# A change to a kernel

A Trainium2 kernel in raw Bass. Each change is traced through the code before it is run; then its result is given, and at the end why.

## The inputs

The reference program's inputs, by name, type and shape:

~~~text
x: float32 [4, 512, 512]
ctx_2048: float32 [4, 64, 512]
mask_BxSxS2_ff0: float32 [4, 512, 64]
g_xattn: float32 [2]
g_ffn: float32 [2]
L0_xattn_wq: float32 [512, 2048]
L0_xattn_wk: float32 [512, 512]
L0_xattn_wv: float32 [512, 512]
L0_xattn_wo: float32 [2048, 512]
L0_xattn_wk_ctx: float32 [512, 512]
L0_xattn_wv_ctx: float32 [512, 512]
L0_xattn_q_norm_w: float32 [128]
L0_xattn_k_norm_w: float32 [128]
L0_ffn_gate_w: float32 [16, 512]
L0_ffn_w_gate: float32 [16, 512, 352]
L0_ffn_w_up: float32 [16, 512, 352]
L0_ffn_w_down: float32 [16, 352, 512]
L0_ffn_sw_gate: float32 [512, 704]
L0_ffn_sw_up: float32 [512, 704]
L0_ffn_sw_down: float32 [704, 512]
L1_xattn_wq: float32 [512, 512]
L1_xattn_bq: float32 [512]
L1_xattn_wk: float32 [512, 512]
L1_xattn_bk: float32 [512]
L1_xattn_wv: float32 [512, 512]
L1_xattn_bv: float32 [512]
L1_xattn_wo: float32 [512, 512]
L1_xattn_bo: float32 [512]
L1_ffn_w1: float32 [2048, 512]
L1_ffn_g1: float32 [512]
L1_ffn_w2: float32 [2048, 512]
L1_ffn_g2: float32 [512]
L1_ffn_w3: float32 [512, 2048]
L1_ffn_g3: float32 [2048]
~~~

## The kernel

This version passes the check below. Parts that the changes do not touch are left out, as marked.

~~~python
from contextlib import ExitStack
import numpy as np
import concourse.bass as bass
from concourse import mybir
F32 = mybir.dt.float32
F32R = mybir.dt.float32r
BF16 = mybir.dt.bfloat16
F16 = mybir.dt.float16
I32 = mybir.dt.int32
ALU = mybir.AluOpType
ACT = mybir.ActivationFunctionType
AX = mybir.AxisListType
P = 128
B = 4
L = 512
D = 512
KD = D // P
NT = B * L // P
BT = L // P
T = 64
HD = 128
KVH = 4
GH = 4
KEYS = T + L
E = 16
TOPK = 4
I = 352
IS = 704
CAP = 256
# ... lines 30 to 42 left out
        self.eng, self.sem, self.before, self.count = eng, sem, 0, 0
    def base(self, before):
        self.before, self.count = before, 0
# ... lines 46 to 50 left out
class Scope:
    def __init__(self, nc, ctx, stage):
        self.nc, self.ctx, self.stage, self.sems = nc, ctx, stage, []
# ... lines 54 to 57 left out
    def sb(self, name, shape, dt=F32):
        return self.ctx.enter_context(self.nc.sbuf_tensor(f"{self.stage}_{name}", shape, dt))
    def ps(self, name, shape, dt=F32):
        return self.ctx.enter_context(self.nc.psum_tensor(f"{self.stage}_{name}", shape, dt))
    def sem(self, name):
        self.sems.append(self.nc.alloc_semaphore(f"{self.stage}_{name}"))
        return self.sems[-1]
def hold(eng):
    eng.nop(nofuse=True)
def mm3(pe, out, lhs_hi, lhs_lo, rhs_hi, rhs_lo, first, last):
    pe.matmul(out, lhs_hi, rhs_lo, start=first, stop=False)
    pe.matmul(out, lhs_lo, rhs_hi, start=False, stop=False)
    return pe.matmul(out, lhs_hi, rhs_hi, start=False, stop=last)
def attention0_stage(nc, x, ident, tri, gates, xT, xh, xl, next_weights, next_loaded, xn_dram, x_in, ctx_in, wq_in, wk_in, wv_in, wo_in, wkc_in, wvc_in, qw_in, kw_in, g_xattn, g_ffn,
# ... lines 72 to 170 left out
    with ExitStack() as ctx:
        s_ = Scope(nc, ctx, "a0")
        raw = s_.sb("raw", [P, KD, 512])
# ... lines 174 to 199 left out
        ssc, msc, src = (s_.sb(n, [P, 2, KVH]) for n in ("ssc", "msc", "src"))
# ... lines 201 to 219 left out
        S = s_.ps("S", [P, 4, 512])
        TR = s_.ps("TR", [P, 2, 512])
# ... lines 222 to 250 left out
        SPLIT = KEYS // 2
        def pair(t, h):
            at = 0 if keys(t) <= 512 else 512 - SPLIT
            return S[:, 2 * (h % 2):2 * (h % 2) + 2].rearrange("p a n -> p (a n)")[:, at:at + keys(t)]
        def tok(t):
# ... lines 256 to 258 left out
        def rows(kt):
            return T if kt == 0 else P
        with nc.Block() as block:
            @block.sync
            def _(sp):
                def load_pair(g, dst, first_in, second_in, sem):
                    for a, src in enumerate((first_in, second_in)):
                        sp.dma_start(dst[:, :, a], src[:, bass.ds(g * HD, HD)].rearrange("(k p) n -> p k n", p=P)).then_inc(sem, 16)
                def load_q(g):
                    sp.dma_start(raw[:], wq_in[:, bass.ds(g * GH * HD, GH * HD)].rearrange("(k p) n -> p k n", p=P)).then_inc(raw_loaded, 16)
                def load_o(g):
                    sp.dma_start(raw[:], wo_in[bass.ds(g * GH * HD, GH * HD), :].rearrange("(k p) n -> p k n", p=P)).then_inc(raw_loaded, 16)
# ... lines 271 to 292 left out
                sp.dma_start(ident[:], consts["ident"]).then_inc(ident_loaded, 16)
# ... lines 294 to 325 left out
                for s in range(SLOTS):
# ... lines 327 to 346 left out
                    for i in range(3):
# ... lines 348 to 352 left out
                        if (s, i) in TERNS:
                            n = TERNS[s, i]
                            sp.wait_ge(piece_used, PIECES + n + 1)
                            store_tern(n)
# ... lines 357 to 365 stand in the diff
                        sp.wait_ge(total_stored, 16)
                        sp.dma_start(pw[:, 0, 0:3 * P], total_dram.rearrange("p j -> (p j)").partition_broadcast(P)).then_inc(total_loaded, 16)
                        sp.wait_ge(mean_ready, 1)
                        load_piece(PIECES)
# ... lines 370 to 379 left out
            def _(act):
                act.wait_ge(ident_loaded, 16)
                act.activation(ident_b[:], ident[:], ACT.Copy).then_inc(half_ready, 1)
                def do(name, i, s, m):
                    if name == "z":
                        act.wait_ge(ctx_turned, i + 1)
                        act.activation(ctxT[i], TR[:, TR_USE["Z", i, 0][0]].rearrange("p (k t) -> p k t", k=KD),
                                       ACT.Copy).then_inc(ctx_copied, 1)
                    if name == "r" and s < SLOTS and row(s, 5, i) is not None:
                        t = row(s, 5, i)
                        act.wait_ge(xn_turned, t + 1)
                        act.activation(xT[:, :, tok(t)], TR[:, TR_USE["R", t, 0][0]].rearrange("p (k t) -> p k t", k=KD),
                                       ACT.Copy).then_inc(xT_ready, 1)
                    if name == "u" and (s == BEGIN or s % PERIOD == PERIOD - 3):
                        t = 0 if s == BEGIN else s + 3
                        if live(t, 0):
                            act.wait_ge(wkv_loaded, 32 * (t // PERIOD + 1))
                            until(act, kv_full, tile, t - 1, m)
                            act.activation(wkvh[:], wkv.rearrange("p k a n -> p k (a n)"), ACT.Copy).then_inc(kvh_ready, 1)
# ... lines 399 to 403 left out
                    if name == "h":
                        act.wait_ge(ck_turned, i + 1)
                        act.activation(kcT[:, i], TR[:, TR_USE["H", i, 0][0]].rearrange("p (h n) -> p h n", h=KVH), ACT.Copy).then_inc(ck_copied, 1)
                    if name == "d":
                        act.wait_ge(cv_full, i + 1)
                        act.activation(vc[:, i], A[:, A_USE["G", i, 0][0]], ACT.Copy).then_inc(cv_copied, 1)
# ... lines 410 to 412 left out
                    if name == "L" and s == SLOTS:
                        act.wait_ge(xT_ready, PERIOD + BT)
                        for k in (0, 2):
                            act.activation(xh[:, k:k + 2], xT[:, k:k + 2, 0:L], ACT.Copy).then_inc(xh_ready, 1)
                    if name == "w" and (s == BEGIN or s % PERIOD in (1, PERIOD - 2)):
                        part = 1 if s % PERIOD == 1 else 0
                        t = 0 if s == BEGIN else s + (2, -1)[part]
                        if live(t, 0):
                            until(act, raw_loaded, loads(part), t, m)
                            until(act, (q_full, wo_full)[part], (tile, opened)[part], t - 1, m)
                            for k in range(KD):
                                act.activation(whi[:, part, k], raw[:, k], ACT.Copy).then_inc(whi_ready, 1)
# ... lines 425 to 428 left out
                    if name == "x" and live(s, 3):
# ... lines 430 to 433 left out
                        act.activation(xch[:, t % 2], xT[:, :, tok(t)], ACT.Copy).then_inc(xhi_ready, 1)
# ... lines 435 to 446 left out
                    if name == "g" and live(s, -1):
                        t = s - 1
                        until(act, p_turned, turn(i), t, m)
                        act.activation(pT[0:rows(i), i % 2], TR[0:rows(i), TR_USE["P", t, i][0]], ACT.Copy).then_inc(pT_ready, 1)
                    if name == "o" and live(s, -1):
                        t = s - 1
                        until(act, o_full, tile, t, m)
                        act.activation(oth[:], A[:, A_USE["V", t, 0][0]], ACT.Copy).then_inc(o_hi, 1)
                    if name == "k" and live(s, 1):
                        t = s + 1
                        until(act, k_turned, tile, t, m)
                        act.activation(kT[:, par(t), key_cols(t)], TR[:, TR_USE["K", t, 0][0], 0:P], ACT.Copy).then_inc(kT_ready, 1)
                    if name == "t" and live(s, 1):
                        t = s + 1
                        until(act, q_turned, tile, t, m)
                        act.activation(qT[:, t % 2], TR[:, TR_USE["T", t, 0][0]], ACT.Copy).then_inc(qT_ready, 1)
                    if name == "v" and live(s, 2):
# ... lines 464 to 468 left out
                        act.activation(vf[:, par(t), 1 + t % BT], bank[:, HD:2 * HD], ACT.Copy).then_inc(kv_act, 1)
# ... lines 470 to 478 left out
            def _(ve):
                ve.memset(mhalf[:], -0.5).then_inc(tab_ready, 1)
                ve.memset(heps[:], HD * 1e-6).then_inc(tab_ready, 1)
                def do(name, i, s, m):
# ... lines 483 to 494 left out
                    if name == "X" and row(s, 5, i) is not None:
# ... lines 496 to 502 left out
                        ve.tensor_scalar(xn[:, u], x[:, t % PERIOD], mv[:, u, 0:1], rstd[:, u:u + 1], ALU.subtract, ALU.mult).then_inc(xn_ready, 1)
                    if name == "r":
# ... lines 505 to 507 left out
                        ve.tensor_copy(xT[:, :, tok(t)], S[:, i].rearrange("p (k t) -> p k t", k=KD)).then_inc(xT_ready, 1)
                    if name == "L" and s == SLOTS + 1:
                        for n, k in enumerate((0, 2)):
                            ve.wait_ge(xh_ready, n + 1)
                            ve.tensor_tensor(xl[:, k:k + 2], xT[:, k:k + 2, 0:L], xh[:, k:k + 2].bitcast(F32), ALU.subtract).then_inc(xl_ready, 1)
# ... lines 513 to 516 left out
                    if name == "u":
                        ve.wait_ge(kvh_ready, 1)
                        ve.tensor_tensor(wkvl[:], wkv.rearrange("p k a n -> p k (a n)"), wkvh[:].bitcast(F32), ALU.subtract).then_inc(kvl_ready, 1)
# ... lines 520 to 550 left out
                    if name == "j" and (s, i) in TERNS:
# ... lines 552 to 559 left out
                        ve.scalar_tensor_tensor(tern[:, u], pw[:, u], thr[:, j:j + 1], below, ALU.is_gt, ALU.subtract).then_inc(piece_used, 1)
# ... lines 561 to 600 left out
            def _(pool):
                pool.wait_ge(tab_ready, 2)
                def do(name, i, s, m):
# ... lines 604 to 607 left out
                    if name == "w" and (s == BEGIN or s % PERIOD in (1, PERIOD - 2)):
                        part = 1 if s % PERIOD == 1 else 0
                        t = 0 if s == BEGIN else s + (2, -1)[part]
                        if live(t, 0):
                            for k in range(KD):
                                until(pool, whi_ready, chunk(part, k), t, m)
                                pool.tensor_tensor(wlo[:, part, k], raw[:, k], whi[:, part, k].bitcast(F32),
                                                   ALU.subtract).then_inc(wlo_ready, 1)
                    if name == "x" and live(s, 3):
                        t = s + 3
                        until(pool, xhi_ready, tile, t, m)
                        pool.tensor_tensor(xcl[:, t % 2], xT[:, :, tok(t)], xch[:, t % 2].bitcast(F32), ALU.subtract).then_inc(xlo_ready, 1)
# ... lines 620 to 636 left out
                    if name == "u" and s % PERIOD == PERIOD - 3:
                        t = s + 3
                        if live(t, 0):
                            pool.wait_ge(kvh_ready, t // PERIOD + 1)
                            pool.tensor_tensor(wkvl[:], wkv.rearrange("p k a n -> p k (a n)"), wkvh[:].bitcast(F32), ALU.subtract).then_inc(kvl_ready, 1)
                    if name == "c":
# ... lines 643 to 645 left out
                        pool.tensor_tensor(src[:, i], msc[:, i], mhalf[:, 0:KVH], ALU.pow).then_inc(ck_rs, 1)
                        pool.wait_ge(ck_done, i + 1)
                        pool.wait_ge(ck_rs, i + 1)
                        pool.tensor_tensor(kc[:, i], kc[:, i], src[:, i].unsqueeze(2).broadcast_to([P, KVH, HD]), ALU.mult).then_inc(ck_ready, 1)
                walk(pool, POOL_ORDER, do)
            @block.tensor
            def _(pe):
# ... lines 653 to 665 left out
                        sem, count = {"P": (pT_ready, turn(before[2])), "T": (qT_ready, tile), "K": (kT_ready, tile),
                                      "Z": (ctx_copied, tile), "R": (xT_ready, tile), "H": (ck_copied, tile)}[before[0]]
                        until(pe, sem, count, before[1], m)
                    return TR[:, bank]
                def do(name, i, s, m):
# ... lines 671 to 711 left out
                    if name == "S":
# ... lines 713 to 720 left out
                        pieces = [(0, nk)] if nk <= 512 else [(0, SPLIT), (SPLIT, nk)]
# ... lines 722 to 724 left out
                    if name == "W":
# ... lines 726 to 730 left out
                        bank, hq = A[:, A_USE["W", t, 0][0]], slice(i * P, (i + 1) * P)
                        last = mm3(pe, bank, oth[:, hq], otl[:, hq], whi[:, 1, i], wlo[:, 1, i], i == 0, i == GH - 1)
                        if i == GH - 1:
                            last.then_inc(wo_full, 1)
                    if name == "k":
# ... lines 736 to 741 left out
                        for k in (2 * i, 2 * i + 1):
                            last = mm3(pe, bank, xch[:, t % 2, k], xcl[:, t % 2, k], wkvh[:, k], wkvl[:, k], k == 0, k == KD - 1)
                        if i == 1:
                            last.then_inc(kv_full, 1)
                    if name == "q":
# ... lines 747 to 750 left out
                        last = mm3(pe, A[:, A_USE["q", t, 0][0]], xch[:, t % 2, i], xcl[:, t % 2, i], whi[:, 0, i], wlo[:, 0, i],
# ... lines 752 to 754 left out
                    if name == "P":
# ... lines 756 to 761 left out
                        for h in range(GH):
                            last = pe.transpose(bank[:, h * P:(h + 1) * P], pr[t % 2][:, h, c0:c0 + P], ident[:])
                        last.then_inc(p_turned, 1)
                    if name == "V":
# ... lines 766 to 771 left out
                        r, nkt = slice(0, rows(i)), t % BT + 2
# ... lines 773 to 775 left out
                    if name == "K":
                        until(pe, q_ready, tile, t, m)
                        bank = bank_of_TR("K", t, 0, s, m)
                        pe.transpose(bank[:, 0:P], qa[:, t % 2, GH], ident[:]).then_inc(k_turned, 1)
                    if name == "T":
                        until(pe, q_ready, tile, t, m)
                        bank = bank_of_TR("T", t, 0, s, m)
                        for h in range(GH):
                            last = pe.transpose(bank[:, h * P:(h + 1) * P], qa[:, t % 2, h], ident[:])
                        last.then_inc(q_turned, 1)
                walk(pe, PE_ORDER, do)
def ffn0_front_stage(nc, x, ident, tri, gates, xT, xh, xl, w_loaded, gate_in, consts, sd_in, ex_raw, ex_loaded, ex_weights,
                     xn_dram, y_dram, y_stored, ids, slot_weight, xg, gathered):
    IT = [P] * 5 + [IS - 5 * P]
# ... lines 790 to 795 stand in the diff
    ES = E * NS
    PARTS = 5
# ... lines 798 to 805 stand in the diff
        dl = s.sb("dl", [R0, NI, D], F32R)
        midh, midl = (s.sb(q, [P, NI, L], F32R) for q in ("midh", "midl"))
        raw = [xT[:, :, L + z * IS:L + (z + 1) * IS] for z in range(2)]
        sil, mid = (s.sb(q, [P, 2, L]) for q in ("sil", "mid"))
        gw = sil[0:E, 0]
        parts_raw = sil[:, 1, 0:NT * TOPK * PARTS]
# ... lines 812 to 835 left out
        choice = [[xT[:, 2 * u + z, 0:NT * ES * PARTS // 4].bitcast(BF16).rearrange("p (t s v) -> p t s v", t=NT // 2, s=ES)
                   for z in range(2)] for u in range(2)]
        GB = s.ps("GB", [P, 2, 512])
        UB = s.ps("UB", [P, 2, 512])
        DN = s.ps("DN", [P, 2, 512])
        LG = s.ps("LG", [P, 512])
# ... lines 842 to 848 stand in the diff
        x_hi, x_lo, gu_full, silu_done, mid_done, mid_hi, mid_lo, dn_full, x_done = (s.sem(q) for q in (
            "x_hi", "x_lo", "gu_full", "silu_done", "mid_done", "mid_hi", "mid_lo", "dn_full", "x_done"))
        centred, exp_done, mask_ready, rank_ready, rows_ready, found_ready, ids_ready = (s.sem(q) for q in (
            "centred", "exp_done", "mask_ready", "rank_ready", "rows_ready", "found_ready", "ids_ready"))
        flat = lambda t: t[:].rearrange("p t e -> p (t e)")
# ... lines 854 to 860 stand in the diff
                sp.dma_start(gw, gate_in).then_inc(gw_loaded, 16)
                sp.dma_start(numbers[:], consts["numbers"].partition_broadcast(P)).then_inc(r_loaded, 16)
# ... lines 863 to 869 stand in the diff
                def store_norm(i):
                    sp.wait_ge(xn_ready, i - BT + 1)
                    sp.dma_start(xn_dram[i * P:(i + 1) * P, :], ring[:, i % RING]).then_inc(stored[i % RING], 16)
                for i in range(BT, NT):
                    store_norm(i)
                for i in range(NT):
                    if i == NT - BT:
                        sp.wait_ge(gu_full, NI * B)
# ... lines 878 to 895 left out
            def _(pe):
                def turn(i):
                    pe.wait_ge(xn_ready, i - BT + 1)
                    if i >= BT + 2:
                        pe.wait_ge(copied, i - BT - 1)
                    for k in range(KD):
                        last = pe.transpose(DN[:, i % 2, k * P:(k + 1) * P], ring[:, i % RING, k * P:(k + 1) * P], ident[:])
                    last.then_inc(turned, 1)
                def logits(i):
                    if i >= BT:
                        pe.wait_ge(copied, i - BT + 1)
                    for k in range(KD):
# ... lines 908 to 925 stand in the diff
                    if n >= 2:
                        pe.wait_ge(x_done, n - 1)
                    tok = slice(i * P, (i + 1) * P)
# ... lines 929 to 939 stand in the diff
                    for t in range(NT - 1):
                        later = NT - 1 - t
                        last = pe.matmul(R[:, (t + 1) * E:NE].rearrange("p (t e) -> p t e", e=E), ones_b[:],
                                         mask_b[:, t:t + 1].broadcast_to([P, later, E]), start=False, stop=later == 1)
                    last.then_inc(rank_ready, 1)
                def collect(j):
                    pe.wait_ge(rows_ready, j + 1)
                    for t in range(NT):
                        last = pe.matmul(R[:, NE:NE + ES * PARTS], at_slot[:, j % 2, t],
# ... lines 949 to 964 stand in the diff
                                turn(i)
                            for i in late(t - 2) if t > 1 else ():
                                logits(i)
                        if b == 2 and t in (2, 4):
                            collect(t // 2 - 1)
# ... lines 970 to 981 stand in the diff
            def _(act):
                def copy(i):
                    act.wait_ge(turned, i - BT + 1)
                    if i == BT:
                        act.wait_ge(w_lo, 2 * KD)
                    act.activation(xT[:, :, i * P:(i + 1) * P], DN[:, i % 2].rearrange("p (k t) -> p k t", k=KD),
                                   ACT.Copy).then_inc(copied, 1)
# ... lines 989 to 998 stand in the diff
                        if b == 0 and t > 0:
# ... lines 1000 to 1018 stand in the diff
                        act.wait_ge(copied, NT - BT)
                        act.wait_ge(centred, 1)
                        act.activation(flat(pm), flat(lg), ACT.Exp).then_inc(exp_done, 1)
# ... lines 1022 to 1024 left out
            def _(ve):
# ... lines 1026 to 1038 left out
                def norm_rows(i):
                    ve.wait_ge(rstd_ready, i - BT + 1)
                    if i >= BT + RING:
                        ve.wait_ge(turned, i - BT - RING + 1)
# ... lines 1043 to 1051 stand in the diff
                    ve.tensor_tensor(dl[q, r], rawd[q, r], dh[q, r].bitcast(F32), ALU.subtract).then_inc(d_lo, 1)
                def split_x(b):
                    ve.wait_ge(x_hi, b)
                    ve.tensor_tensor(xl[:], xT[:, :, b * L:(b + 1) * L], xh[:].bitcast(F32), ALU.subtract).then_inc(x_lo, 1)
# ... lines 1056 to 1064 stand in the diff
                def route_centre():
                    for r in range(RING):
                        ve.wait_ge(stored[r], 16 * (NT - BT) // RING)
                    ve.wait_ge(turned, NT - BT)
# ... lines 1069 to 1072 left out
                    ve.tensor_tensor(lg[:], lg[:], spread(red), ALU.subtract).then_inc(centred, 1)
# ... lines 1074 to 1097 left out
                def route_positions():
                    step(ve.tensor_tensor_scan(flat(pos), ones[:], flat(mask), 0.0, ALU.mult, ALU.add))
                    step(ve.tensor_tensor(pos[:], pos[:], mask[:], ALU.subtract))
                    ve.wait_ge(r_loaded, 48)
                    step(ve.tensor_tensor(pos[:], pos[:], toff.unsqueeze(2).broadcast_to([P, NT, E]), ALU.subtract))
                def route_slots():
                    ve.wait_ge(rank_ready, 1)
                    step(ve.tensor_copy(flat(rank), R[:, 0:NE]))
# ... lines 1106 to 1109 left out
                    step(ve.scalar_tensor_tensor(flat(part), flat(part), NOWHERE, flat(valid), ALU.subtract, ALU.mult))
# ... lines 1111 to 1119 left out
                def route_parts():
                    for v in range(2, PARTS):
                        src = at_weight if v == 2 else rest
                        step(ve.tensor_copy(parts[:, :, :, v], src[:]))
                        if v + 1 < PARTS:
                            step(ve.tensor_tensor(rest[:], src[:], parts[:, :, :, v], ALU.subtract))
                def route_partition(j):
                    if j >= 2:
                        ve.wait_ge(found_ready, j - 1)
                    c.link(ve.tensor_tensor(at_slot[:, j % 2], slots_of.unsqueeze(1).broadcast_to([P, NT, P]),
                                            at_part[:, j].unsqueeze(2).broadcast_to([P, NT, P]), ALU.is_equal))
                def route_rows(j):
                    step(ve.tensor_tensor(at_expert[:], halves_of.unsqueeze(1).broadcast_to([P, NT, ES]),
                                          at_half[:, j].unsqueeze(2).broadcast_to([P, NT, ES]), ALU.is_equal))
                    for z in range(2):
                        ts = slice(z * NT // 2, (z + 1) * NT // 2)
                        c.link(ve.tensor_tensor(choice[j % 2][z], at_expert[:, ts].unsqueeze(3).broadcast_to([P, NT // 2, ES, PARTS]),
                                                parts[:, j, ts].unsqueeze(2).broadcast_to([P, NT // 2, ES, PARTS]), ALU.mult))
                    c.order()
                    ve.sem_inc(rows_ready, 1)
                def route_table():
                    ve.wait_ge(found_ready, TOPK)
                    step(ve.tensor_copy(found[:].rearrange("p s v -> p (s v)"), R[:, NE:NE + ES * PARTS]))
# ... lines 1143 to 1149 left out
                    ve.tensor_copy(ids[:], number[:]).then_inc(ids_ready, 1)
                ve.memset(mhalf[:], -0.5).then_inc(half_ready, 1)
                for j in range(2):
                    for k in range(KD):
# ... lines 1154 to 1159 stand in the diff
                            for i in late(t):
                                norm_sums(i)
                            for i in late(t):
                                norm_rows(i)
                        if (b, t) == (0, 0):
                            ve.wait_ge(r_loaded, 48)
                            ve.wait_ge(gw_turned, 1)
# ... lines 1167 to 1171 left out
                            ve.sem_inc(parts_taken, 1)
# ... lines 1173 to 1182 left out
                            if t == 5:
                                route_positions()
                        if b == 2:
                            if t in (0, 1, 3):
# ... lines 1187 to 1201 stand in the diff
                            route_slots()
                        if b == 1:
                            route_choice(i)
                        if (b, i) == (1, BT - 1):
# ... lines 1206 to 1208 left out
def expert_parts(side):
    gu = KD * I
    return (side[:, 0:gu].rearrange("p (k n) -> p k n", k=KD), side[:, gu:2 * gu].rearrange("p (k n) -> p k n", k=KD),
            side[:, 2 * gu:2 * gu + EXPERT_TILES * D].rearrange("p (k n) -> p k n", k=EXPERT_TILES))
def load_expert(sp, raw, loaded, e, wg_in, wu_in, wd_in):
    g, up, d = expert_parts(raw)
    for dst, src in ((g, wg_in), (up, wu_in)):
        sp.dma_start(dst, src[bass.ds(e, 1)].rearrange("o (k p) n -> p (o k) n", p=P)).then_inc(loaded, 16)
# ... lines 1217 to 1220 left out
def experts_stage(nc, ident, xn_dram, y_dram, y_stored, wg_in, wu_in, wd_in, raw, loaded, ids, slot_weight, xg, gathered, eo, added, load_next,
                  homes, attention, x, mean, at, gates, mask_in, att_loaded, x_loaded):
    IT = [(0, 128), (128, 128), (256, 96)]
    NI = len(IT)
    NS = CAP // P
    GU = KD * I
    FULL = 2 * GU + (NI - 1) * D
    TAIL = IT[-1][1]
    NW = 3
    with ExitStack() as ctx:
        s = Scope(nc, ctx, "e")
        whi, wlo, xgh, xgl, sil, midh, midl = homes["sbuf"]
        TR, GUP, MID, DN = homes["psum"]
        mid = MID[:, :, 0:CAP]
# ... lines 1235 to 1239 left out
        kvT = raw[:, 0, 0:2 * KD * D].rearrange("p (w k n) -> p w k n", w=2, k=KD)
        ones, nbig = raw[:, 0, 2 * KD * D:2 * KD * D + P], raw[:, 0, 2 * KD * D + P:2 * KD * D + P + 1]
        wi = raw[:, 1, 0:2 * KD * D].rearrange("p (w o n) -> p w o n", w=2, o=KD)
# ... lines 1243 to 1250 left out
        *w_loaded, ctx_loaded, bias_loaded = att_loaded
# ... lines 1252 to 1258 left out
        gu_full, silu_done, mid_done, mid_hi, mid_lo = (s.sem(q) for q in ("gu_full", "silu_done", "mid_done", "mid_hi", "mid_lo"))
        dn_full, dn_copied = s.sem("dn_full"), s.sem("dn_copied")
        def pieces(j):
            if j < 2:
                return [(slice(0, P), slice(j * GU, (j + 1) * GU))]
            return [(slice(0, P), slice(2 * GU, FULL)), (slice(0, TAIL), slice(FULL, FULL + D))]
        with nc.Block() as block:
            @block.sync
            def _(sp):
# ... lines 1268 to 1273 left out
                sp.wait_ge(dn_full, NS * E)
# ... lines 1275 to 1278 left out
                for b in range(B):
                    sp.dma_start(x[:, b * BT:(b + 1) * BT, :],
                                 y_dram[b * L:(b + 1) * L].rearrange("(t p) d -> p t d", p=P)).then_inc(x_loaded[b], 16)
                sp.wait_ge(mask_loaded, 16)
            @block.gpsimd
            def _(pool):
# ... lines 1285 to 1291 left out
                def split_lo(e):
                    for j in (1,) if e == 0 else range(2):
                        pool.wait_ge(whi_ready, NW * e + j + 1)
                        pool.wait_ge(gu_lo, 2 * e + j)
                        for q, cs in pieces(j):
                            pool.tensor_tensor(wlo[e % 2][q, cs], raw[q, e % 2, cs], whi[e % 2][q, cs].bitcast(F32),
                                               ALU.subtract).then_inc(gu_lo, 1)
# ... lines 1299 to 1315 left out
                pool.wait_ge(dn_full, NS * (E - 1))
# ... lines 1317 to 1319 left out
                for side in range(2):
                    pool.memset(vbd[side * T:(side + 1) * T, :, :, 2 * D1 + side], 1.0).then_inc(const_ready, 1)
                add(E - 1)
            @block.tensor
            def _(pe):
# ... lines 1325 to 1337 left out
                def att_turn(n):
                    if n == 0:
                        pe.wait_ge(ctx_loaded, 16)
                    if n in (2, 2 + KD):
                        pe.wait_ge(w_loaded[n // (2 + KD)], 16)
# ... lines 1343 to 1347 left out
                def keys(o):
                    if o == 0:
                        for n in (3, 5):
                            wait_copy(n)
                        pe.wait_ge(mid_done, NI * E)
# ... lines 1353 to 1374 left out
                for e in range(E):
                    u = e % 2
                    gh, uh, dh = expert_parts(whi[u])
                    gl, ul, dl = expert_parts(wlo[u])
                    pe.wait_ge(x_lo, e + 1)
                    for t, (i0, rows) in enumerate(IT):
                        n = NI * e + t
                        if n >= 2:
                            pe.wait_ge(mid_done, n - 1)
                        for side, (wh, wl) in enumerate(((gh, gl), (uh, ul))):
                            if t == 0:
                                pe.wait_ge(gu_lo, 2 * e + side + 1)
# ... lines 1387 to 1396 left out
                    for t in range(NS):
                        if e >= 1:
                            pe.wait_ge(dn_copied, NS * (e - 1) + t + 1)
                        for k, (i0, rows) in enumerate(IT):
                            if t == 0:
                                pe.wait_ge(mid_lo, NI * e + k + 1)
                            tok = slice(t * P, (t + 1) * P)
# ... lines 1404 to 1497 left out
            def _(ve):
                def split_x(e):
                    ve.wait_ge(x_hi, e + 1)
                    for t in range(NS):
                        tok = slice(t * P, (t + 1) * P)
# ... lines 1503 to 1534 left out
                def values(t):
# ... lines 1536 to 1538 left out
                    for half in range(2):
                        src = vs[half * T:(half + 1) * T, t].rearrange("p (j s d) -> p j s d", s=2, d=D1)
# ... lines 1541 to 1604 left out
def attention1_ffn1_homes(nc, kept, right, sb):
    def at_right(name, shape, dt=F32):
        return right.enter_context(nc.sbuf_tensor(name, shape, dt, side="right"))
# ... lines 1608 to 1638 left out
def attention1_ffn1_stage(nc, x, x_loaded, ident, gates, wT, sq, bq, gsw, gbo, mask, kbd, vbd, g12, g3, w12T, w3T, at, out, prefetch, homes):
# ... lines 1640 to 1699 left out
    with ExitStack() as ctx:
# ... lines 1701 to 1730 left out
        with nc.Block() as block:
            @block.sync
            def _(sp):
                prefetch(sp, turned)
                out_rows = out.rearrange("b t d -> (b t) d")
# ... lines 1736 to 2138 left out
def build(nc, a, consts, out):
    with ExitStack() as ctx:
        def sb(scope, name, shape, dt=F32):
            return scope.enter_context(nc.sbuf_tensor(name, shape, dt))
        x = sb(ctx, "x_res", [P, NT, D])
        ident = sb(ctx, "ident_f32", [P, P])
        tri = sb(ctx, "tri_f32", [P, P])
        gates = sb(ctx, "gates", [P, 4])
        mean, at = sb(ctx, "mean", [P, 3]), sb(ctx, "at", [P, 3])
# ... lines 2148 to 2153 left out
        RAW, OUT = [P, 2, 2 * KD * I + EXPERT_TILES * D], [P, 2, CAP // P, D]
        with nc.sbuf_tensor("expert_out", OUT, F32, side="right") as eo, nc.sbuf_tensor("expert_raw", RAW, F32, side="right") as raw:
            pass
        rows = ctx.enter_context(ExitStack())
        xT = rows.enter_context(nc.sbuf_tensor("xT", [P, KD, B * L], F32, side="right"))
        xh, xl = (rows.enter_context(nc.sbuf_tensor(q, [P, KD, L], F32R, side="right")) for q in ("xh", "xl"))
# ... lines 2160 to 2169 left out
        with ExitStack() as layer:
# ... lines 2171 to 2192 left out
            bridge.enter_context(nc.sbuf_tensor("expert_out_kept", OUT, F32, side="right"))
            bridge.enter_context(nc.sbuf_tensor("expert_raw_kept", RAW, F32, side="right"))
            with ExitStack() as experts:
                HALVES, TURNED, MIDDLE = [P, 2 * KD * I + EXPERT_TILES * D], [P, 2, KD, CAP], [P, 2, EXPERT_TILES, CAP]
                pairs = [[sb(experts, f"e_w{half}{u}", HALVES, F32R) for half in ("hi", "lo")] for u in range(2)]
                xgh, xgl = (sb(experts, f"e_xg{half}", TURNED, F32R) for half in "hl")
                sil = sb(experts, "e_sil", [P, 2, CAP])
                midh, midl = (sb(experts, f"e_mid{half}", MIDDLE, F32R) for half in "hl")
                psum = [experts.enter_context(nc.psum_tensor(f"e_{q}", shape, F32)) for q, shape in (
# ... lines 2202 to 2214 left out
            w12T = [weights.enter_context(nc.sbuf_tensor(f"w12T{j}", [P, KD, F1], BF16, side="right")) for j in range(2)]
# ... lines 2216 to 2267 left out
~~~

## The check

Each version is built for the chip and then run in the instruction-level simulator with its race detector on. The run must end, and the outputs must be finite and agree with the reference within bounds. A version can fail by a data race, a semaphore race, a deadlock, NaN or inf, wrong values, a read of memory that it has not written, or a refusal by the build. The simulator fills memory that was never written with NaN and refuses most reads of bytes that still belong to an earlier tile.

## Change 1, to the kernel above

~~~diff
--- before.py
+++ after.py
@@ -357,9 +357,12 @@
                             load_piece(PIECES + n + 2)
                     if s == NEXT_WEIGHTS_SLOT:
                         sp.wait_ge(xlo_ready, s + 4)
-                        for j, src in enumerate(next_weights):
+                        for j, (src, pieces) in enumerate(zip(next_weights, ([(0, IS)], [(IS // P * P, IS), (0, IS // P * P)]))):
                             for k in range(KD):
-                                sp.dma_start(xT[:, k, L + j * IS:L + (j + 1) * IS], src[k * P:(k + 1) * P]).then_inc(next_loaded[j][k], 16)
+                                at = L + j * IS
+                                for lo, hi in pieces:
+                                    sp.dma_start(xT[:, k, at:at + hi - lo], src[k * P:(k + 1) * P, lo:hi]).then_inc(next_loaded[j][k], 16)
+                                    at += hi - lo
                     if s == TOTAL_SLOT:
                         sp.wait_ge(total_ready, 1)
                         sp.dma_start(total_dram, thr[:]).then_inc(total_stored, 16)
@@ -790,6 +793,9 @@
     AT = [sum(IT[:j]) for j in range(len(IT))]
     NI = len(IT)
     R0 = IT[0]
+    LAST = NI - 1
+    TAIL = IT[LAST]
+    UP = slice(TAIL, 2 * TAIL)
     NE = NT * E
     RING = 4
     NS = CAP // P
@@ -798,8 +804,7 @@
     NOWHERE = 999.0
     with ExitStack() as ctx:
         s = Scope(nc, ctx, "m")
-        gh, gl, uh, ul = (ctx.enter_context(nc.sbuf_tensor(f"m_{q}", [P, KD, IS], F32R, side="right"))
-                          for q in ("gh", "gl", "uh", "ul"))
+        guh, gul = (ctx.enter_context(nc.sbuf_tensor(f"m_{q}", [P, KD, 2 * IS], F32R, side="right")) for q in ("guh", "gul"))
         dh = s.sb("dh", [R0, NI, D], F32R)
         with ExitStack() as early:
             rawd = early.enter_context(nc.sbuf_tensor("m_landing", [R0, NI, D], F32))
@@ -842,7 +847,7 @@
         R = s.ps("R", [P, 512])
         d_loaded, gw_loaded, r_loaded = s.sem("d_loaded"), s.sem("gw_loaded"), s.sem("r_loaded")
         w_hi, w_lo, d_hi, d_lo = s.sem("w_hi"), s.sem("w_lo"), s.sem("d_hi"), s.sem("d_lo")
-        parts_taken = s.sem("parts_taken")
+        parts_taken, tail_hi, d_copied, clear_ready = s.sem("parts_taken"), s.sem("tail_hi"), s.sem("d_copied"), s.sem("clear_ready")
         half_ready, dve, var_ready, rstd_ready, xn_ready = (s.sem(q) for q in ("half_ready", "dve", "var_ready", "rstd_ready", "xn_ready"))
         stored = [s.sem(f"stored{r}") for r in range(RING)]
         turned, copied, gw_turned, gw_ready, lg_ready = (s.sem(q) for q in ("turned", "copied", "gw_turned", "gw_ready", "lg_ready"))
@@ -854,7 +859,11 @@
         def late(t):
             return (BT + 2 * t, BT + 2 * t + 1)
         def down_pieces():
-            return [(slice(0, R0), slice(0, 3)), (slice(0, R0), slice(3, NI - 1)), (slice(0, IT[-1]), slice(NI - 1, NI))]
+            return [(slice(0, R0), slice(0, 3)), (slice(0, R0), slice(3, LAST)), (slice(0, TAIL), slice(LAST, NI))]
+        def out_rows(t):
+            return slice(0, IT[t]) if t < LAST else UP
+        def side(j):
+            return slice(j * IS, (j + 1) * IS)
         with nc.Block() as block:
             @block.sync
             def _(sp):
@@ -863,7 +872,8 @@
                 sp.dma_start(spare[:], consts["spare"]).then_inc(r_loaded, 16)
                 sp.dma_start(parts_raw, consts["parts"]).then_inc(r_loaded, 16)
                 sp.dma_start(rawd[:, 0:NI - 1], sd_in[0:AT[-1]].rearrange("(k p) n -> p k n", p=R0)).then_inc(d_loaded, 16)
-                sp.dma_start(rawd[0:IT[-1], NI - 1], sd_in[AT[-1]:IS]).then_inc(d_loaded, 16)
+                for rows in (slice(0, TAIL), UP):
+                    sp.dma_start(rawd[rows, LAST], sd_in[AT[LAST]:IS]).then_inc(d_loaded, 16)
                 for t in range(NS):
                     for rows in (xn_dram, y_dram):
                         sp.dma_start(rows[(NT + t) * P:(NT + t + 1) * P, :], consts["pad"]).then_inc(y_stored, 16)
@@ -908,18 +918,30 @@
                         last = pe.matmul(LG[:, i * E:(i + 1) * E], xT[:, k, i * P:(i + 1) * P], gwT[:, k], start=k == 0, stop=k == KD - 1)
                     if i == NT - 1:
                         last.then_inc(lg_ready, 1)
+                def turn_gates():
+                    pe.wait_ge(gw_loaded, 16)
+                    for k in range(KD):
+                        last = pe.transpose(R[:, k * E:(k + 1) * E], gw[:, k * P:(k + 1) * P], ident[0:E, 0:E])
+                    last.then_inc(gw_turned, 1)
                 def gate_up(b, t):
                     n = NI * b + t
                     if t == 0 and b > 0:
                         pe.wait_ge(x_lo, b)
                     if n >= 2:
                         pe.wait_ge(mid_done, n - 1)
-                    cs = slice(AT[t], AT[t] + IT[t])
-                    for j, (bank, wh, wl) in enumerate(((GB, gh, gl), (UB, uh, ul))):
+                    if t == LAST:
+                        cs = slice(AT[t], AT[t] + P)
                         for k in range(KD):
-                            if n == 0:
-                                pe.wait_ge(w_lo, j * KD + k + 1)
-                            last = mm3(pe, bank[0:IT[t], t % 2], wh[:, k, cs], wl[:, k, cs], xh[:, k], xl[:, k], k == 0, k == KD - 1)
+                            last = mm3(pe, GB[:, t % 2], guh[:, k, cs], gul[:, k, cs], xh[:, k], xl[:, k], k == 0, k == KD - 1)
+                    else:
+                        for j, bank in enumerate((GB, UB)):
+                            cs = slice(AT[t] + j * (IS + TAIL), AT[t] + j * (IS + TAIL) + P)
+                            for k in range(KD):
+                                if n == 0:
+                                    pe.wait_ge(w_lo, j * KD + k + 1)
+                                last = mm3(pe, bank[:, t % 2], guh[:, k, cs], gul[:, k, cs], xh[:, k], xl[:, k], k == 0, k == KD - 1)
+                            if n == 0 and j == 0:
+                                turn_gates()
                     last.then_inc(gu_full, 1)
                 def down(b, i):
                     n = BT * b + i
@@ -929,11 +951,16 @@
                     for k in range(NI):
                         if i == 0:
                             pe.wait_ge(mid_lo, NI * b + k + 1)
+                        if i == 0 and k == LAST:
+                            pe.wait_ge(tail_hi, b + 1)
                         if n == 0 and k == 0:
                             pe.wait_ge(d_lo, len(down_pieces()))
-                        last = mm3(pe, DN[:, i % 2], midh[0:IT[k], k, tok], midl[0:IT[k], k, tok], dh[0:IT[k], k], dl[0:IT[k], k],
-                                   k == 0, k == NI - 1)
-                    last.then_inc(dn_full, 1)
+                            pe.wait_ge(d_copied, 1)
+                            pe.wait_ge(clear_ready, 1)
+                        if k < LAST:
+                            mm3(pe, DN[:, i % 2], midh[:, k, tok], midl[:, k, tok], dh[:, k], dl[:, k], k == 0, False)
+                    pe.matmul(DN[:, i % 2], midl[:, LAST, tok], dl[:, LAST], start=False, stop=False)
+                    pe.matmul(DN[:, i % 2], midh[:, LAST, tok], dl[:, LAST], start=False, stop=True).then_inc(dn_full, 1)
                 def ranks():
                     pe.wait_ge(mask_ready, 1)
                     pe.matmul(R[:, 0:NE], tri_b[:], flat(mask_b), start=True, stop=False)
@@ -949,16 +976,13 @@
                                          choice[j % 2][2 * t // NT][:, t % (NT // 2)].rearrange("p s v -> p (s v)"),
                                          start=j == 0 and t == 0, stop=j == TOPK - 1 and t == NT - 1)
                     last.then_inc(found_ready, 1)
-                pe.wait_ge(gw_loaded, 16)
-                for k in range(KD):
-                    last = pe.transpose(R[:, k * E:(k + 1) * E], gw[:, k * P:(k + 1) * P], ident[0:E, 0:E])
-                last.then_inc(gw_turned, 1)
                 for b in range(B):
                     for t in range(NI):
                         gate_up(b, t)
                         if (b, t) == (0, 0):
                             pe.wait_ge(gw_ready, 1)
-                            for i in range(BT):
+                        if b == 0 and t < 2:
+                            for i in (2 * t, 2 * t + 1):
                                 logits(i)
                         if b == 0:
                             for i in late(t - 1) if t > 0 else ():
@@ -970,12 +994,15 @@
                     if b == 0:
                         for i in late(NI - 1):
                             turn(i)
-                        for i in (*late(NI - 2), *late(NI - 1)):
+                        for i in late(NI - 2):
                             logits(i)
                     if b == 1:
                         ranks()
                     for i in range(BT):
                         down(b, i)
+                        if (b, i) == (0, 0):
+                            for r in late(NI - 1):
+                                logits(r)
                         if b == 2 and i in (0, 2):
                             collect(2 + i // 2)
             @block.scalar
@@ -989,10 +1016,10 @@
                 def split_x(b):
                     act.wait_ge(gu_full, NI * b)
                     act.activation(xh[:], xT[:, :, b * L:(b + 1) * L], ACT.Copy).then_inc(x_hi, 1)
-                for j, hi in enumerate((gh, uh)):
+                for j in range(2):
                     for k in range(KD):
-                        act.wait_ge(w_loaded[j][k], 16)
-                        act.activation(hi[:, k], raw[j][:, k], ACT.Copy).then_inc(w_hi, 1)
+                        act.wait_ge(w_loaded[j][k], 16 * (j + 1))
+                        act.activation(guh[:, k, side(j)], raw[j][:, k], ACT.Copy).then_inc(w_hi, 1)
                 for b in range(B):
                     for t in range(NI):
                         n = NI * b + t
@@ -1000,19 +1027,23 @@
                             for i in late(t - 1):
                                 copy(i)
                         if n == 1:
-                            act.wait_ge(d_loaded, 32)
+                            act.wait_ge(d_loaded, 48)
                             for q, r in down_pieces():
                                 act.activation(dh[q, r], rawd[q, r], ACT.Copy).then_inc(d_hi, 1)
+                            act.activation(dl[UP, LAST], rawd[UP, LAST], ACT.Copy).then_inc(d_copied, 1)
                         act.wait_ge(gu_full, n + 1)
                         if n >= 2:
                             act.wait_ge(mid_done, n - 1)
                         if n == 1:
                             act.wait_ge(parts_taken, 1)
-                        act.activation(sil[0:IT[t], t % 2], GB[0:IT[t], t % 2], ACT.Silu).then_inc(silu_done, 1)
+                        r = out_rows(t)
+                        act.activation(sil[r, t % 2], GB[0:IT[t], t % 2], ACT.Silu).then_inc(silu_done, 1)
                         if t == 0 and b > 0:
                             act.wait_ge(dn_full, BT * b)
                         act.wait_ge(mid_done, n + 1)
-                        act.activation(midh[0:IT[t], t], mid[0:IT[t], t % 2], ACT.Copy).then_inc(mid_hi, 1)
+                        act.activation(midh[r, t], mid[r, t % 2], ACT.Copy).then_inc(mid_hi, 1)
+                        if t == LAST:
+                            act.activation(midh[0:TAIL, t], mid[r, t % 2], ACT.Copy).then_inc(tail_hi, 1)
                     if b == 0:
                         for i in late(NI - 1):
                             copy(i)
@@ -1043,9 +1074,8 @@
                         ve.wait_ge(stored[i % RING], 16 * ((i - BT) // RING))
                     ve.tensor_scalar(ring[:, i % RING], x[:, i], mv[:, i % 2, 0:1], rstd[:, i % 2], ALU.subtract, ALU.mult).then_inc(xn_ready, 1)
                 def split_weight(j, k):
-                    hi, lo = ((gh, gl), (uh, ul))[j]
                     ve.wait_ge(w_hi, KD * j + k + 1)
-                    ve.tensor_tensor(lo[:, k], raw[j][:, k], hi[:, k].bitcast(F32), ALU.subtract).then_inc(w_lo, 1)
+                    ve.tensor_tensor(gul[:, k, side(j)], raw[j][:, k], guh[:, k, side(j)].bitcast(F32), ALU.subtract).then_inc(w_lo, 1)
                 def split_down(n):
                     q, r = down_pieces()[n]
                     ve.wait_ge(d_hi, n + 1)
@@ -1056,9 +1086,10 @@
                 def group(b, t):
                     n = NI * b + t
                     ve.wait_ge(silu_done, n + 1)
-                    ve.tensor_tensor(mid[0:IT[t], t % 2], UB[0:IT[t], t % 2], sil[0:IT[t], t % 2], ALU.mult).then_inc(mid_done, 1)
+                    r, up = out_rows(t), GB if t == LAST else UB
+                    ve.tensor_tensor(mid[r, t % 2], up[r, t % 2], sil[r, t % 2], ALU.mult).then_inc(mid_done, 1)
                     ve.wait_ge(mid_hi, n + 1)
-                    ve.tensor_tensor(midl[0:IT[t], t], mid[0:IT[t], t % 2], midh[0:IT[t], t].bitcast(F32), ALU.subtract).then_inc(mid_lo, 1)
+                    ve.tensor_tensor(midl[r, t], mid[r, t % 2], midh[r, t].bitcast(F32), ALU.subtract).then_inc(mid_lo, 1)
                 def add(n):
                     ve.wait_ge(dn_full, n + 1)
                     ve.scalar_tensor_tensor(x[:, n], DN[:, n % 2], gates[:, 1:2], x[:, n], ALU.mult, ALU.add).then_inc(x_done, 1)
@@ -1154,6 +1185,7 @@
                         split_weight(j, k)
                 ve.wait_ge(gw_turned, 1)
                 ve.tensor_copy(gwT[:], R[:, 0:KD * E].rearrange("p (k e) -> p k e", k=KD)).then_inc(gw_ready, 1)
+                ve.memset(midl[0:TAIL, LAST].bitcast(F32), 0.0).then_inc(clear_ready, 1)
                 for b in range(B):
                     for t in range(NI):
                         if b == 0:
@@ -1187,15 +1219,15 @@
                                 route_partition((t + 1) // 2)
                             if t in (0, 2, 4):
                                 route_rows(t // 2)
-                            if t == 5:
-                                route_partition(3)
-                                route_rows(3)
                     if b == 0:
                         route_centre()
                     if b + 1 < B:
                         split_x(b + 1)
                     for i in range(BT):
                         add(BT * b + i)
+                        if (b, i) == (2, 0):
+                            route_partition(3)
+                            route_rows(3)
                         if (b, i) == (0, 0):
                             route_probabilities()
                         if (b, i) == (1, 0):
~~~

### Trace

1. The diff, hunk by hunk.
 - a0, sync: the up weights land in `xT` as two column pieces, tail (640..704) first; `next_loaded[1][k]` gets two increments of 16.
 - Constants: `LAST` = 5, `TAIL` = 64, `UP` = 64..128.
 - Buffers: `gh, gl, uh, ul` become `guh, gul`, [128, 4, 1408].
 - New semaphores `tail_hi`, `d_copied`, `clear_ready`; helpers `out_rows`, `side`.
 - Sync: the down tail is loaded into both halves of `rawd[:, 5]`.
 - PE: `turn_gates` moves inside `gate_up(0,0)`; the last `gate_up` is one 128-column group into `GB`; `down` has a two-matmul tail; `logits` are spread out, and `late(5)` goes after `down(0,0)`.
 - ACT: load counts 16 and 32, `d_loaded` 48, shifted rows, two writes of the `midh` tail.
 - DVE: `gul` split, `group` from `GB` at the tail, memset of `midl[0:64, 5]`, `route_partition(3)` and `route_rows(3)` moved into b = 2 after `add(8)`.

2. Weight layout. For j = 1, `at` starts at 512+704 = 1216; the tail fills 64 columns, then columns 0..640 follow, ending at 1920, under 2048. In `guh`, columns 0..703 are gate, 704..767 the up tail, 768..1407 up 0..639. Gate t = 0 reads 0..127 and up t = 0 reads 768..895; t = 4 reads 512..639 and 1280..1407. At t = 5 `slice(640, 768)` is gate tail then up tail, so `GB[:, 1]` holds gate on partitions 0..63 and up on 64..127. The values match the intent.

3. Could ACT start on half of an up chunk? Two DMAs give 32 in total, and `act.wait_ge(w_loaded[j][k], 16 * (j + 1))` asks 32 for j = 1. The Trainium skill states that only the full count means landed, and 32 is the full count. `d_loaded` has three DMAs, and 48 is awaited. Both close.

4. The `down` tail arithmetic. `dl` is allocated after `early` closes, so it plausibly takes the bytes of `rawd`, making `dl = rawd - dh` in place. Rows 0..63 of `dl[:, 5]` then hold the low half, and `act.activation(dl[UP, LAST], rawd[UP, LAST], ACT.Copy)` puts the rounded high half on rows 64..127. `midl` is 0 on rows 0..63 and low on `UP`; `midh` is high on both. The first tail matmul gives lo·hi; the second gives hi·lo + hi·hi. All three terms are present, and `d_copied` and `clear_ready` are awaited at n = 0, k = 0. Whether an omitted line views `midl` for scratch is not printed.

5. Tail operands. `group(0,5)` reads `GB[UP, 1]` and `sil[UP, 1]`: one PSUM input and matching start partitions. Is `mid[UP, 1]` still being read by the `tail_hi` copy when DVE rewrites it at n = 7? That write needs `silu_done` 8, and ACT, a strict FIFO, issues that silu after the `tail_hi` copy. `midh[0:64, 5]` of the next b is written after `act.wait_ge(dn_full, BT * b)`. The second DVE write into `midl` slot 5 touches rows `UP` only, so the zeros survive.

6. Moved `turn_gates`. It reads `gw = sil[0:E, 0]`; the first silu overwrites it. That silu waits for `gu_full` 1, attached to the last up matmul, issued after the transposes; the skill says matmuls complete in program order. Deadlock? DVE runs all eight `split_weight` calls without needing PE, then waits for `gw_turned`. PE needs `w_lo` 4, does the transposes, then needs `w_lo` 8. There is no cycle.

7. Moved `logits`. `late(5)` = (14, 15). The old tail of b = 0 was `turn(14)`, `turn(15)`, `logits(12..15)`, then `down(0,0)`. `logits(i)` carries `pe.wait_ge(copied, i - BT + 1)`, so `logits(14)` and `logits(15)` carried waits for 11 and 12. Those waits are what stood before `down(0,0)`. Now the order is `turn(14)`, `turn(15)`, `logits(12)`, `logits(13)`, `down(0,0)`, `logits(14)`, `logits(15)`.

8. Which bank is at stake? `turn(14)` transposes into `DN[:, 0]`, `turn(15)` into `DN[:, 1]`. ACT's `copy(14)` reads `DN[:, 14 % 2]` = `DN[:, 0]` and takes `copied` to 11. `down(0,0)` writes `DN[:, 0]` with `k == 0` as start. Does anything order that write after `copy(14)`?
 - `turn(15)` waits for `copied` ≥ 10, that is `copy(13)`.
 - `logits(13)` waits for 13-4+1 = 10, again `copy(13)`.
 - `down(0,0)`: `x_done` is skipped at n = 0; at k = 0 it waits for `mid_lo` 1, `d_lo` 3, `d_copied` 1 and `clear_ready` 1.

9. Could one of those imply `copied` 11? On ACT, `copy(14)` is in `if b == 0: for i in late(NI - 1): copy(i)`, after the whole t loop, hence after silu 5, the `midh` writes and `tail_hi`. `d_copied` is posted at n = 1, long before. `mid_lo` 1 and `clear_ready` are early DVE work. `d_lo` comes from `split_down`, which waits only for `d_hi`, posted at n = 1; its call site is omitted, yet printed DVE code has no wait on `copied`, and `lg_ready` cannot precede it because `logits(15)` now follows `down(0,0)`. Even `tail_hi` 1 and `mid_lo` 6 at k = 5 precede `copy(14)` on ACT, and they come after the k = 0 writes.

10. Schedule. After `logits(13)`, PE can start the k = 0 matmul into `DN[:, 0]` at once, since its four waits were likely met during the t loop. ACT meanwhile has silu 5, a wait for `mid_done` 6, and two copies to issue before `copy(14)`. The overwrite of the transposed rows of token tile 14 is therefore unordered with, and probably ahead of, ACT's read. The new wait for 11 in `logits(14)` comes after the write.

11. The other bank: `down(0,1)` writes `DN[:, 1]` after `logits(15)` waited for `copied` 12, so it is covered. Only `DN[:, 0]` is exposed.

12. Remaining places. `route_partition(3)` after `add(8)`: it waits for `found_ready` 2, reached by `collect(1)` at b = 2, t = 4. PE's `collect(3)` follows `down(2,2)`, which needs `x_done` 9, given by `add(8)` before the routing. No cycle. The memset through `bitcast(F32)` on an F32R buffer writes zero; the Trainium skill does not say whether a builder check objects.

13. Weighing. The layout, the three-term tail and the semaphore counts hold. The moved `logits(14)`/`logits(15)` took with them the only waits protecting `copy(14)`'s read of `DN[:, 0]` from `down(0,0)`. The forecast is a reported data race on PSUM; wrong logits for tile 14 would be its later consequence. A builder refusal over the bitcast memset is a smaller alternative.

Verdict before the run: it fails with a data race (chance of passing: 5 in 100).

### Result

The version failed with a data race.

~~~text
PsumBankConflict: PSUM bank conflict (core 0): Activation READ(m_DN) and the earlier PE WRITE(m_DN) both use PSUM bank 4, partitions 0-31, and nothing orders them: the earlier instruction is PE instruction #4675 and engine Activation is only synchronized with PE instructions through #4660.
Prior Instruction I-13021 :  PE Matmult out=[dt.float32@m_DN_set:[[1024, 128], [1, 512]]] in=[dt.float32r@m_dh_set:[[3072, 128], [1, 512]], dt.float32r@m_midh_set:[[3072, 128], [1, 128]]] start_tensor_calc=False stop_tensor_calc=False tile_size=(128, 128) tile_position=(0, 0) 
Current Instruction I-13919 : ACT Activation wait:S[m_turned]>=11 out=[dt.float32@xT_set+1792:[[8192, 128], [2048, 4], [1, 128]]] in=[dt.float32@m_DN_set:[[1024, 128], [1, 512]], 0, 1, 0] func=ActivationFunctionType.Copy  update:S[m_copied]++1
~~~

## Trying a fix

Steps 8 and 9 found this fault. The Activation side, `m_turned>=11`, is `copy(14)`; the PE side, #4675, is a k = 0 matmul of `down(0,0)` into `DN[:, 0]`. The repair supplies `copied` 11 before `down(0,0)` and leaves `logits(14)` and `logits(15)` where the change put them.

~~~diff
--- before.py
+++ after.py
@@ -997,4 +997,5 @@
                         for i in late(NI - 2):
                             logits(i)
+                        pe.wait_ge(copied, NT - BT - 1)
                     if b == 1:
                         ranks()
~~~

`NT - BT - 1` is 11, the count that `copy(14)` posts, so its read of `DN[:, 0]` ends before `down(0,0)` writes. That copy needs only `turn(14)`, already issued, and ACT and DVE work that waits for no `down`, so no cycle arises. `DN[:, 1]` stays covered by the wait for 12 in `logits(15)`. The remaining risk is a second fault in the new tail or in left-out lines that this one hid. Chance of passing: 85 in 100.

The patched version passed the check.

The pass confirms that ordering `down(0,0)` after `copy(14)` ends the report; the patched version was not run on a chip. The patch cures the fault and keeps both moved `logits`. Every matmul of `down(0,0)` now comes after that read, as it must, since all of them write `DN[:, 0]`. The same wait could stand beside `d_copied` in `down`.

## Why change 1 failed

The rule is on the Trainium skill's PSUM page: two engines on one bank and quadrant need ordering, and the hardware does not arbitrate. Before the change, `pe.wait_ge(copied, i - BT + 1)` in `logits(14)` and `logits(15)` stood ahead of `down(0,0)` and ordered it after both copies. A chip would be exposed to a collision or an overwritten tile 14 (not run).

The trace in hindsight. The forecast of the trace was right. Steps 7 to 10 decided it, and their finding holds. One detail in step 9 is off: DVE, not ACT, posts `mid_lo` 6, and nothing orders it against `copy(14)`. It only follows `mid_hi` 6, which ACT posts before that copy, so it still could not stand for `copied` 11.

The result settles step 12's doubt: the memset through `bitcast(F32)` did not stop the build. Step 4 guessed that `dl` reuses the bytes of `rawd`; its arithmetic holds either way, since ACT writes `dl[UP, LAST]` itself and `split_down` writes the other rows. Step 9 could not see the call site of `split_down`; the report that nothing orders the two accesses shows that `d_lo` did not supply the order. Wrong logits for tile 14, in step 13, were not observed: the run stopped at the conflict.

To carry over. When work on one engine is moved later past a write to a shared PSUM bank, list the semaphore waits that move with it and check that the write is still ordered, directly or through a chain of waits, after the other engines' earlier reads and writes of the same bank and quadrant.
